# A change to a kernel

A Trainium2 kernel in raw Bass. Each change is traced through the code before it is run; then its result is given, and at the end why.

## The inputs

The reference program's inputs, by name, type and shape:

~~~text
L0_attn_a_x: float32 [2, 1024, 256]
L0_attn_a_Wq: float32 [256, 256]
L0_attn_a_Wk: float32 [256, 64]
L0_attn_a_Wv: float32 [256, 64]
L0_attn_a_Wo: float32 [256, 256]
L0_attn_a_b_out: float32 [256]
L0_attn_b_W_in: float32 [768, 256]
L0_attn_b_b_in: float32 [768]
L0_attn_b_W_out: float32 [256, 256]
L0_attn_b_b_out: float32 [256]
L0_ffn_Wr: float32 [256, 4]
L0_ffn_br: float32 [4]
L0_ffn_Wg: float32 [4, 256, 1024]
L0_ffn_Wu: float32 [4, 256, 1024]
L0_ffn_Wd: float32 [4, 1024, 256]
L1_attn_a_Wq: float32 [256, 256]
L1_attn_a_bq: float32 [256]
L1_attn_a_Wk: float32 [256, 256]
L1_attn_a_bk: float32 [256]
L1_attn_a_Wv: float32 [256, 256]
L1_attn_a_bv: float32 [256]
L1_attn_a_Wo: float32 [256, 256]
L1_attn_a_bo: float32 [256]
L1_attn_b_Wq: float32 [256, 256]
L1_attn_b_bq: float32 [256]
L1_attn_b_Wk: float32 [64, 256]
L1_attn_b_bk: float32 [64]
L1_attn_b_Wv: float32 [64, 256]
L1_attn_b_bv: float32 [64]
L1_attn_b_Wo: float32 [256, 256]
L1_attn_b_bo: float32 [256]
L1_ffn_gate_w: float32 [256, 8]
L1_ffn_w_gate: float32 [8, 256, 176]
L1_ffn_w_up: float32 [8, 256, 176]
L1_ffn_w_down: float32 [8, 176, 256]
L1_ffn_sw_gate: float32 [256, 352]
L1_ffn_sw_up: float32 [256, 352]
L1_ffn_sw_down: float32 [352, 256]
~~~

## The kernel

This version passes the check below. Parts that the changes do not touch are left out, as marked.

~~~python
from contextlib import ExitStack
import concourse.bass as bass
from concourse import mybir
ALU = mybir.AluOpType
ACT = mybir.ActivationFunctionType
AX_X = mybir.AxisListType.X
F32 = mybir.dt.float32
BF16 = mybir.dt.bfloat16
U32 = mybir.dt.uint32
P = 128
D = 256
FT = D // P
NB, SEQ = 2, 1024
NTOK = NB * SEQ
NT = NTOK // P
BT = SEQ // P
NG = NT // 4
LN_EPS = 1e-5
L1_TILES = 2 * NT + 8 - 1
RING = 3
O_RING = 5
GQ = 4
QK_COLS = D + D // GQ
NEG = -1e30
COLS = [(half, j) for half in range(2) for j in range(4 * half + 4)]
STEPS = [(i, j, c) for c, (half, j) in enumerate(COLS) for i in range(max(j, 4 * half), 4 * half + 4)]
LAST_STEP = [max(s for s, step in enumerate(STEPS) if step[2] == c) for c in range(len(COLS))]
MAX_STEPS = [(0, i, h) for i in range(4) for h in (0, 2)] + [(1, i, h) for i in range(4, 8) for h in range(GQ)]
SLOTS = 3
ST_BANKS, ACC_BANK = (4, 5, 7), 6
P_RING = 4
PARTS = 5
P_AT = 16384
RING_UNIT = len(MAX_STEPS) + 4
class Order:
    def __init__(self, max_at, turn_max1, turn_out1, turn_out0, turn_max0, values_at, acc_out1, acc_out0, own_at=()):
        self.max_at, self.own_at = max_at, own_at
        self.turn_max1, self.turn_out1, self.turn_out0, self.turn_max0 = turn_max1, turn_out1, turn_out0, turn_max0
        self.values_at, self.acc_out1, self.acc_out0 = values_at, acc_out1, acc_out0
    def maxima(self, s):
        return [k for k, at in enumerate(self.max_at) if at == s]
    def own_maxima(self, s):
        return [k for k, at in enumerate(self.own_at, len(MAX_STEPS) - len(self.own_at)) if at == s]
    def values(self, s):
        return [(at // len(STEPS), col) for col, at in enumerate(self.values_at) if at % len(STEPS) == s]
VALUES_8 = [8, 11, 14, 15, 18, 25, 28, 30, 34, 35, 36, 38]
VALUES_16 = [9, 10, 11, 16, 18, 23, 27, 29, 33, 35, 36, 37]
ORDERS = {
    8: (Order([5, 7, 8, 8, 8, 8, 9, 10, 12, 14, 15, 15, 17, 18, 20, 24, 25, 26, 27, 29, 30, 31, 33, 35],
              5, None, 22, 19, VALUES_8, 2, 15, [0, 1, 1, 1, 1, 1, 1, 1, 2, 5, 5, 5]),
        Order([0, 1, 1, 3, 4, 7, 8, 9, 10, 13, 14, 15, 16, 18, 19, 20, 23, 25, 26, 28, 29, 31, 33, 35],
              2, 5, 22, 30, VALUES_8, 2, 15)),
    16: (Order([7, 9, 9, 9, 9, 10, 10, 11, 12, 13, 16, 17, 18, 22, 23, 24, 26, 27, 28, 29, 30, 31, 34, 35],
               7, None, 19, 20, VALUES_16, 6, 15, [0, 0, 0, 0, 1, 1, 2, 4, 5, 6, 7, 7]),
         Order([0, 1, 1, 3, 4, 5, 7, 9, 10, 10, 11, 12, 13, 17, 17, 19, 23, 26, 27, 28, 28, 31, 33, 34],
               2, 20, 24, 15, VALUES_16, 6, 15)),
}
SPLIT_AT = {8: 7, 16: 9}
class Core:
    def __init__(self, nc, ctx):
        self.nc, self.ctx, self.shared, self.counted = nc, ctx, {}, {}
        self.x = self.sb("x_res", [P, NT, D], F32)
        self.yn = self.sb("y_norm", [P, NT, D], F32)
        self.yt = self.sb("y_t", [P, FT, NTOK], F32)
        self.cx_pad = self.sb("ctx", [P, NT * D + D], F32)
        self.cx = self.cx_pad[:, 0:NT * D]
        self.stats = self.sb("ln_stats", [P, NT, 6], F32)
        self.mv = self.sb("ln_mv", [P, NT, 2], F32)
        self.rstd = self.sb("ln_rstd", [P, NT], F32)
        self.vareps = self.sb("ln_vareps", [P, NT], F32)
        self.mhalf = self.sb("minus_half", [P, NT], F32)
        self.half = self.sb("plus_half", [P, NT], F32)
        self.identf = self.sb("identf", [P, P], F32)
        self.identb = self.sb("identb", [P, P], BF16)
        self.minus = self.sb("minus_identb", [P, P], BF16)
        self.region = {"w": self.sb("region_w", [P, 24576], F32), "a": self.sb("region_a", [P, 11450], F32)}
        self.psum = ctx.enter_context(nc.psum_tensor("psum", [P, 8, 512], F32))
        self.bank = [self.psum[:, i, :] for i in range(8)]
        self.tokens = nc.dram_tensor("token_rows", [P + NTOK, D], F32, kind="Internal").ap()
# ... lines 80 to 85 stand in the diff
            held = self.sb(f"router_{w.name}", [P, (FT + 1) * e], F32)
            to_w, to_b = held[:, 0:FT * e].rearrange("p (f e) -> p f e", f=FT), held[:, FT * e:]
            self.router_loads.append((to_w, w.rearrange("(f p) e -> p f e", p=P)))
            if bias is not None:
                self.router_loads.append((to_b, bias.partition_broadcast(P)))
            self.routers[w.name] = to_w, to_b
        return self.routers[w.name]
    def sb(self, name, shape, dt):
        return self.ctx.enter_context(self.nc.sbuf_tensor(name, shape, dt))
    def sem(self, name):
        return self.ctx.enter_context(self.nc.semaphore(name))
    def shared_sem(self, name):
        if name not in self.shared:
            self.shared[name] = self.sem(name)
        return self.shared[name]
class Carve:
    def __init__(self, region, at=0):
        self.region, self.at = region, at
    def take(self, free, dt=F32, parts=P):
        n = 1
        for f in free:
            n *= f
        words = n if dt == F32 else (n + 1) // 2
        v = self.region[0:parts, self.at:self.at + words]
        self.at += words
        assert self.at <= self.region.shape[1], self.at
        if dt != F32:
            v = v.bitcast(dt)
        if len(free) == 2:
            v = v.rearrange("p (a b) -> p a b", a=free[0])
        if len(free) == 3:
            v = v.rearrange("p (a b c) -> p a b c", a=free[0], b=free[1])
        return v
def over(ap, axis, n):
    shape = list(ap.shape)
    return ap.unsqueeze(axis).to_broadcast(shape[:axis] + [n] + shape[axis:])
class Counted:
    def __init__(self, sem, base):
        self.sem, self.base = sem, base
    def at(self, n):
        return n + self.base if self.base else n
class Stage:
    def count(self, c, kind, **totals):
        counted = []
        for name, total in totals.items():
            key = f"{kind}_{name}"
            sem, base = c.counted.get(key) or (c.sem(key), 0)
            counted.append(Counted(sem, base))
            c.counted[key] = (sem, base + total)
        return counted
    next_norm, turns_next_norm, pairs_of_next = None, False, False
    def finish_vector(self, dve, n): pass
    def tile_done(self, dve, t): pass
    def before_turn(self, pe, g): pass
    def behind_copies(self, act, g): pass
    def products_free(self, pe): pass
    def before_pair(self, dve, n): pass
    def sync(self, sp): pass
    def gpsimd(self, pool): pass
    def scalar(self, act): pass
    def tensor(self, pe): pass
    def vector(self, dve): pass
class Start(Stage):
    def __init__(self, c, x, identf, identb):
        self.c, self.x_dram, self.identf, self.identb = c, x, identf, identb
        self.x_in = [c.sem(f"x_in{g}") for g in range(NG)]
        self.const_in = c.sem("const_in")
        self.consts = c.sem("consts_set")
        self.minus_set = c.sem("minus_set")
        self.zeros = c.cx_pad[:, NT * D:NT * D + D]
    def sync(self, sp):
        c = self.c
        x = self.x_dram.rearrange("b (t p) d -> p (b t) d", p=P)
        for g in range(NG):
            sp.dma_start(c.x[:, 4 * g:4 * g + 4, :], x[:, 4 * g:4 * g + 4, :]).then_inc(self.x_in[g], 16)
        sp.dma_start(c.identf[:, :], self.identf).then_inc(self.const_in, 16)
        sp.dma_start(c.identb[:, :], self.identb).then_inc(self.const_in, 16)
# ... lines 163 to 166 left out
        sp.wait_ge(self.consts, 3)
        sp.dma_start(c.tokens[0:P, :], self.zeros).then_inc(c.zeros_out, 16)
    def gpsimd(self, pool):
        c = self.c
        pool.memset(c.mhalf[:, :], -0.5).then_inc(self.consts, 1)
        pool.memset(c.half[:, :], 0.5).then_inc(self.consts, 1)
        pool.memset(self.zeros, 0.0).then_inc(self.consts, 1)
        pool.wait_ge(self.consts, 3)
    def finish_vector(self, dve, n):
        dve.wait_ge(self.x_in[n // 2], 16)
    def scalar(self, act):
        act.wait_ge(self.const_in, 32)
        act.activation(self.c.minus[:, :], self.c.identb[:, :], ACT.Copy, scale=-1.0).then_inc(self.minus_set, 1)
    def tensor(self, pe):
        pe.wait_ge(self.const_in, 32)
        pe.wait_ge(self.minus_set, 1)
class LayerNorm(Stage):
    def __init__(self, c, k, before):
        self.c, self.k, self.before = c, k, before
        self.stat = c.shared_sem("ln_stat")
        self.aggr = c.shared_sem("ln_aggr")
        self.veps = c.shared_sem("ln_veps")
        self.rstd = c.shared_sem("ln_rstd")
        self.norm = c.shared_sem("ln_norm")
        self.turned = c.shared_sem("ln_turned")
        self.yt0 = c.shared_sem("ln_yt0")
        self.yt1 = c.shared_sem("ln_yt1")
        self.yt1_last = c.shared_sem("ln_yt1_last")
        before.next_norm = self
        self.early = None
    def ready(self, eng, g):
        last = g == NG - 1
        eng.wait_ge(self.yt0, NG * self.k + g + 1)
        eng.wait_ge(self.yt1, (NG - 1) * self.k + (g if last else g + 1))
        if last:
            eng.wait_ge(self.yt1_last, self.k + 1)
    def normed(self, eng, t):
        eng.wait_ge(self.norm, NT * self.k + t + 1)
    def vector(self, dve):
        c, k = self.c, self.k
        if not self.before.pairs_of_next:
            for n in range(NT // 2):
                self.pair(dve, n)
        self.normalize(dve, NT // 2 - 1)
        dve.wait_ge(self.turned, FT * NG * (k + 1))
        dve.tensor_copy(c.yt[:, 1, 512 * (NG - 1):], self.bank(NG - 1, 1)[:, :]).then_inc(self.yt1_last, 1)
    def pair(self, dve, n):
        c, k = self.c, self.k
        self.before.finish_vector(dve, n)
        for t in (2 * n, 2 * n + 1):
            self.before.tile_done(dve, t)
            dve.bn_stats(c.stats[:, t, :], c.x[:, t, :]).then_inc(self.stat, 1)
        for t in (2 * n, 2 * n + 1):
            dve.wait_ge(self.stat, NT * k + t + 1)
            dve.bn_aggr(c.mv[:, t, :], c.stats[:, t, :]).then_inc(self.aggr, 1)
        if n:
            self.normalize(dve, n - 1)
    def normalize(self, dve, n):
        c, k = self.c, self.k
        dve.wait_ge(self.rstd, NT // 2 * k + n + 1)
        for t in (2 * n, 2 * n + 1):
            dve.tensor_scalar(c.yn[:, t, :], c.x[:, t, :], c.mv[:, t, 0:1], c.rstd[:, t:t + 1],
                              ALU.subtract, ALU.mult).then_inc(self.norm, 1)
    def gpsimd(self, pool):
        c, k, pairs = self.c, self.k, NT // 2
        for n in range(pairs):
            s = slice(2 * n, 2 * n + 2)
            pool.wait_ge(self.aggr, NT * k + 2 * n + 2)
            pool.tensor_scalar(c.vareps[:, s], c.mv[:, s, 1], LN_EPS, None, ALU.add).then_inc(self.veps, 1)
            pool.wait_ge(self.veps, pairs * k + n + 1)
            pool.tensor_tensor(c.rstd[:, s], c.vareps[:, s], c.mhalf[:, s], ALU.pow).then_inc(self.rstd, 1)
    def bank(self, g, f):
        return self.c.bank[((2, 2, 6, 4)[g] if self.before.pairs_of_next else 4 + 2 * (g % 2)) + f]
    def turn(self, pe, g):
        c, k = self.c, self.k
# ... lines 242 to 247 stand in the diff
                if last >= 0 and q == 0:
                    if f == 0:
                        pe.wait_ge(self.yt0, NG * k + last + 1)
                    else:
                        pe.wait_ge(self.yt1, (NG - 1) * k + last + 1)
                for i in (q, q + 1):
                    mm = pe.transpose(self.bank(g, f)[:, P * i:P * i + P],
                                      c.yn[:, 4 * g + i, P * f:P * f + P], c.identf[:, :])
                if q == 2:
# ... lines 257 to 262 stand in the diff
        c, k = self.c, self.k
        for g in range(NG):
            for f, done in enumerate((self.yt0, self.yt1)[0:2 if g < NG - 1 else 1]):
                act.wait_ge(self.turned, FT * (NG * k + g) + f + 1)
                act.activation(c.yt[:, f, 512 * g:512 * g + 512], self.bank(g, f)[:, :],
                               ACT.Copy).then_inc(done, 1)
            if self.early:
                self.early.behind_copies(act, g)
class Project(Stage):
    turns_next_norm = True
    def __init__(self, c, k, mixer, w):
        self.c, self.k, self.source, self.w, self.before = c, k, mixer.source, w, mixer.finished
        self.products_free = mixer.products_free
        self.before_pair, mixer.project = mixer.before_pair, self
        self.turned = c.shared_sem("project_turned")
        self.ot0 = c.shared_sem("project_ot0")
        self.ot1 = c.shared_sem("project_ot1")
        self.ot1_first = c.shared_sem("project_ot1_first")
        self.prod = c.shared_sem("project_prod")
        self.added = c.shared_sem("project_added")
    def tensor(self, pe):
        c, k = self.c, self.k
        def copied(f, g):
            if f == 0:
                pe.wait_ge(self.ot0, NG * k + g + 1)
            elif g == 0:
                pe.wait_ge(self.ot1_first, k + 1)
            else:
                pe.wait_ge(self.ot1, (NG - 1) * k + g)
        def turn(g):
            self.before(pe, g)
            for f in range(FT):
                if g >= 2:
                    copied(f, g - 2)
                for q in range(4):
                    mm = pe.transpose(c.bank[4 + 2 * (g % 2) + f][:, P * q:P * q + P],
                                      self.source(4 * g + q, f), c.identf[:, :])
                mm.then_inc(self.turned, 1)
        def multiply(g):
            copied(0, g)
            copied(1, g)
            if g == 0:
                self.products_free(pe)
            for q in range(4):
                t = 4 * g + q
                if t >= 4:
                    pe.wait_ge(self.added, NT * k + t - 3)
                for f in range(FT):
                    mm = pe.matmul(c.bank[q][:, 0:D], c.yt[:, f, P * t:P * t + P], self.w(t, f),
                                   start=(f == 0), stop=(f == FT - 1))
                mm.then_inc(self.prod, 1)
        for g in range(NG):
            turn(g)
            if g:
                multiply(g - 1)
        self.next_norm.turn(pe, 0)
        multiply(NG - 1)
        for g in range(1, NG):
            self.next_norm.turn(pe, g)
    def scalar(self, act):
        c, k = self.c, self.k
        for g in range(NG):
            for f, done in enumerate((self.ot0, self.ot1)[0:2 if g else 1]):
                act.wait_ge(self.turned, FT * (NG * k + g) + f + 1)
                act.activation(c.yt[:, f, 512 * g:512 * g + 512], c.bank[4 + 2 * (g % 2) + f][:, :],
                               ACT.Copy).then_inc(done, 1)
    def vector(self, dve):
        c, k = self.c, self.k
        dve.wait_ge(self.turned, FT * (NG * k + 1))
        dve.tensor_copy(c.yt[:, 1, 0:512], c.bank[5][:, :]).then_inc(self.ot1_first, 1)
    def finish_vector(self, dve, n):
        c, k = self.c, self.k
        self.before_pair(dve, n)
        for t in (2 * n, 2 * n + 1):
            dve.wait_ge(self.prod, NT * k + t + 1)
            dve.tensor_tensor(c.x[:, t, :], c.bank[t % 4][:, 0:D], c.x[:, t, :], ALU.add).then_inc(self.added, 1)
# ... lines 339 to 344 left out
class Attention(Stage):
    def __init__(self, c, name, ln, hd, w, wo, tables, bias, bias_out, mask_q, identb, side_loads, late_loads, first_load):
# ... lines 347 to 351 left out
        self.dram = dict(w=w, wo=wo, tables=tables, bias=bias, bias_out=bias_out, mq=mask_q, identb=identb)
# ... lines 353 to 369 left out
        self.kp = [r.take([SEQ], BF16) for _ in range(SLOTS)]
        self.vp = [r.take([BT, 32]) for _ in range(SLOTS)]
        self.mparts = [r.take([4, P], BF16) for _ in range(2)]
        self.mneg = [r.take([4, GQ]) for _ in range(2)]
        self.mrest = [r.take([4, GQ]) for _ in range(2)]
        self.mrows = [r.take([512], BF16) for _ in range(2)]
        self.rden = [r.take([4, GQ]) for _ in range(2)]
# ... lines 377 to 379 left out
        both = r.at
# ... lines 381 to 385 left out
        self.rot = [cx.take([QK_COLS]) for _ in range(2)]
        self.rotb = [cx.take([QK_COLS]) for _ in range(2)]
        self.qk = [cx.take([QK_COLS]) for _ in range(4)]
        self.parts = [at.take([3, 512], BF16) for at in (r, r, r, cx, cx)]
        r = Carve(c.region["a"], both)
        self.acc = [r.take([512]) for _ in range(2)]
        r = Carve(c.region["w"], P_AT)
        self.p = [r.take([GQ, 4, P]) for _ in range(P_RING)]
# ... lines 394 to 466 left out
    def sync(self, sp):
# ... lines 468 to 477 left out
        if self.max_at:
            sp.dma_start(self.mq_low[64:P], d["mq"][0:64, :]).then_inc(self.wo_in.sem, 16)
            sp.dma_start(self.ident_low[64:P], d["identb"][0:64, :]).then_inc(self.wo_in.sem, 16)
# ... lines 481 to 615 left out
    def vector(self, dve):
# ... lines 617 to 622 left out
        def rotate(t):
# ... lines 624 to 628 left out
            cos = over(self.cos[:, bt, :], 1, heads)
# ... lines 630 to 635 left out
            if hd == 8:
                h = hd // 2
                dve.tensor_tensor(aa, z, cos, ALU.mult).then_inc(self.rotm.sem, 1)
                dve.tensor_tensor(bb[:, :, 0:h], z[:, :, h:hd], over(self.sin[:, bt, 0:h], 1, heads),
                                  ALU.mult).then_inc(self.rotm.sem, 1)
                dve.tensor_tensor(bb[:, :, h:hd], z[:, :, 0:h], over(self.sin[:, bt, h:hd], 1, heads),
# ... lines 642 to 672 left out
        def normalize(u, half):
# ... lines 674 to 679 left out
            dve.tensor_tensor(dst.rearrange("p i (h d) -> p i h d", d=hd), z[:, :, :, 0:hd],
                              over(self.rden[half], 3, hd), ALU.mult).then_inc(self.ring_done.sem, 1)
# ... lines 682 to 762 left out
    def tensor(self, pe):
# ... lines 764 to 819 left out
        def max_scores(u, k, slot):
# ... lines 821 to 828 left out
            for b in range(2):
# ... lines 830 to 836 left out
                               skip_group_check=True)
                if diag and self.max_at:
                    pe.matmul(bank[:, n - P:n], self.ident_low[64:P], self.mq_low[64:P], start=False, stop=False,
                              skip_group_check=True)
                    mm = pe.matmul(bank[:, n - 64:n], c.identb[64:P, :], self.mq[64:P, 64:P], start=False, stop=True,
                                   skip_group_check=True)
                elif diag:
                    mm = pe.matmul(bank[:, n - P:n], c.identb[:, :], self.mq, start=False, stop=True,
                                   skip_group_check=True)
            mm.then_inc(self.ring.sem, 1)
        def turn_max(u, half):
            pe.wait_ge(self.m_neg.sem, self.m_neg.at(u * 8 + (4 * half + 4)))
            self.out_of_ring(pe, self.ring_turn_max(u, half) - 2)
            for i in range(4):
                mm = pe.transpose(c.bank[self.turn_max_bank(u, half)].bitcast(BF16)[:, P * i:P * i + P],
                                  self.mparts[half][:, i, :], c.identb[:, :])
            mm.then_inc(self.ring.sem, 1)
        def turn_out(u, half):
            pe.wait_ge(self.acc_out.sem, self.acc_out.at(u * 2 + half + 1))
            self.out_of_ring(pe, self.ring_turn_out(u, half) - 2)
            for i in range(4):
                mm = pe.transpose(c.bank[self.turn_out_bank(u, half)][:, P * i:P * i + P],
                                  self.acc[half][:, P * i:P * i + P], c.identf[:, :])
            mm.then_inc(self.ring.sem, 1)
        def scores(u, s, slot, first):
            i, j, col = STEPS[s]
            if s == 0 and self.max_at:
                pe.wait_ge(self.q_in0.sem, self.q_in0.at((u + 1) * (16 * len(self.terms))))
                pe.wait_ge(self.k_in0.sem, self.k_in0.at((u + 1) * 48))
            if s == 0 or s == 10:
                rows_in = self.m_in[0 if s == 0 else 1]
                pe.wait_ge(rows_in.sem, rows_in.at((u + 1) * 16))
            if not (first and s < 3):
                pe.wait_ge(self.exp.sem, self.exp.at(u * len(STEPS) + (s - 2)))
            bank = c.bank[ST_BANKS[s % 3]]
            mm = pe.matmul(bank[:, :], self.kp[slot][0:self.srows, P * j:P * j + P],
                           self.qp[slot][0:self.srows, :, P * i:P * i + P],
                           start=True, stop=True)
            mm.then_inc(self.st.sem, 1)
        def values(u, col, slot, first):
            half, j = COLS[col]
            if col == 0:
                pe.wait_ge(self.vp_in.sem, self.vp_in.at(u + 1))
            if col == 4 or (col == 0 and not first):
                pe.wait_ge(self.acc_out.sem, self.acc_out.at(u * 2 + (1 if col else 0)))
            pe.wait_ge(self.exp.sem, self.exp.at(u * len(STEPS) + (LAST_STEP[col] + 1)))
            if j >= 4 * half:
                pe.wait_ge(self.masked.sem, self.masked.at(u * BT + (j + 1)))
            lo = max(j - 4 * half, 0)
            for h in range(GQ):
                mm = pe.matmul(c.bank[ACC_BANK][32 * h:32 * h + 32, P * lo:512], self.vp[slot][:, j, :],
                               self.p[col % P_RING][:, h, lo:4, :], start=(j == 0), stop=(j == 4 * half + 3))
            mm.then_inc(self.pv.sem, 1)
        def unit(u, slot, left):
            first = u == 0
            order = self.first_order if first else self.order
            for s in range(len(STEPS)):
                scores(u, s, slot, first)
                for k in order.own_maxima(s):
                    max_scores(u, k, slot)
                if s == order.turn_max1 and first:
                    turn_max(u, 1)
                if left:
                    for k in order.maxima(s):
                        max_scores(u + 1, k, (slot + 1) % SLOTS)
                if s == order.turn_max1 and not first:
                    turn_max(u, 1)
                if s == order.turn_out1:
                    turn_out(u - 1, 1)
                if s == order.turn_out0:
                    turn_out(u, 0)
                if s == order.turn_max0 and left:
                    turn_max(u + 1, 0)
                for late, col in order.values(s):
                    if not late:
# ... lines 912 to 922 stand in the diff
            if at >= len(STEPS):
                values(self.units - 1, col, (self.units - 1) % SLOTS, False)
        turn_out(self.units - 1, 1)
    def source(self, t, f):
        return self.c.cx[:, D * t + P * f:D * t + P * f + P]
    def finished(self, pe, g):
        if g == 0:
            self.out_of_ring(pe, RING_UNIT * self.units - 1)
class Routing(Stage):
    START_AT = -(P - 1) / (2 * P)
    BIG = float(3 << 22)
    def __init__(self, c, kind, ln, experts, top, w, bias, const, carve, **more):
        self.c, self.ln, self.e, self.top, self.dram_w, self.dram_b = c, ln, experts, top, w, bias
        self.tiles = top * NT + experts - 1
        self.const = const
        assert experts * (NT + 1) <= 512 and self.tiles <= L1_TILES
        r, e = carve, experts
        late = Carve(c.region["a"], c.region["a"].shape[1] - top * NT)
        self.weight = [late.take([NT]) for _ in range(top)]
        self.w, self.b = c.router(w, bias)
        t = lambda: r.take([NT, e])
        self.order, self.z, self.pr, self.left, self.eq, self.place = t(), t(), t(), t(), t(), t()
        self.s = r.take([NT])
        self.second = r.take([NT])
        self.total = r.take([NT])
        self.logits = r.take([512])
        self.hitb = r.take([NT, e], BF16)
        self.hit = [t() for _ in range(top)] if top == 2 else [self.hitb]
        self.lower = r.take([P], BF16)
        self.ones = r.take([P], BF16)
        self.edges = r.take([NT])
        self.numbers = r.take([self.tiles])
        self.over_edge = r.take([e - 1, NT])
        self.prefix = [r.take([e // 2 + e]) for _ in range(2)]
        self.starts = self.prefix[(e.bit_length() - 1) % 2][:, e // 2:]
        self.start_rows = r.take([e])
        self.placef = r.take([NT])
        self.past = r.take([self.tiles, e - 1])
        self.ownerf = r.take([self.tiles])
        self.owner = r.take([self.tiles]).bitcast(U32)
        self.steps = 0
        tiles = self.tiles
        self.lane_row = r.take([P], BF16)
        self.lane_col = r.take([1])
        self.first_row = r.take([NT])
        self.numbers_big = r.take([tiles])
        self.tile_big = r.take([NT])
        self.tile_rows = r.take([NT])
        self.lane = [r.take([NT], BF16) for _ in range(top)]
        self.lane_hot = [r.take([NT, P], BF16) for _ in range(top)]
        self.row_parts = [r.take([NT, 3 * tiles], BF16) for _ in range(top)]
        self.in_tile = [parts[:, :, 2 * tiles:3 * tiles] for parts in self.row_parts]
        self.rowf = r.take([tiles])
        self.row_in = r.take([tiles]).bitcast(U32)
        self.row_out = self.row_in
        self.spare_rows = P if top == 1 else O_RING * P
        if top == 2:
            self.row_outf = r.take([tiles])
            self.spare = r.take([tiles])
            self.row_out = r.take([tiles]).bitcast(U32)
        all_steps = (13 if top == 2 else 6) + 4 + (e.bit_length() - 1) + 5 * top + 2 + 2 + (4 if top == 2 else 0)
        ln.early = self
        (self.const_in, self.prod, self.logits_set, self.step, self.shifted, self.exp, self.orders, self.hits, self.before,
         self.owners, self.counters, self.stored, self.hot, self.tile_hot, self.scaled, self.found, self.rows_set) = self.count(
            c, "routing", const_in=64, prod=3, logits_set=2, step=all_steps, shifted=top, exp=top,
            orders=e + (O_RING if top == 2 else 0), hits=1, before=1, owners=1, counters=7, stored=16 * NG, hot=4 * top, tile_hot=2 * top, scaled=top,
            found=1 + top, rows_set=top)
        self.more = self.count(c, kind, **more)
    def sync(self, sp):
        q = self.const
        for dst, src in ((self.lower, q["lower"]), (self.ones, q["ones"]),
                         (self.edges, q["edges"].partition_broadcast(P)),
                         (self.numbers, q["numbers"][0:self.tiles].partition_broadcast(P))):
            sp.dma_start(dst, src).then_inc(self.const_in.sem, 16)
    def rows_of(self, rows, start, g):
# ... lines 998 to 1022 left out
    def multiply_logits(self, pe, g):
        c, e = self.c, self.e
        self.ln.ready(pe, g)
        if g == 0:
            self.w_loaded(pe)
            self.ln.before.done(pe, NG - 1)
        bank = c.bank[2 if g < NG - 1 else 1]
# ... lines 1030 to 1045 left out
    def scalar(self, act):
        c, early = self.c, P * (NG - 1)
        act.wait_ge(self.prod.sem, self.prod.at(1))
        act.activation(self.logits[:, 0:early], c.bank[2][:, 0:early], ACT.Copy).then_inc(self.logits_set.sem, 1)
        act.wait_ge(self.prod.sem, self.prod.at(2))
        act.activation(self.logits[:, early:512], c.bank[1][:, early:512], ACT.Copy).then_inc(self.logits_set.sem, 1)
# ... lines 1052 to 1060 left out
    def choose(self, dve):
        c, e = self.c, self.e
        wide = lambda v: over(v, 2, e)
        by_token = lambda v: over(v, 1, NT)
# ... lines 1065 to 1097 left out
    def count_before(self, pe):
        e, before = self.e, self.c.bank[3]
        pe.wait_ge(self.const_in.sem, self.const_in.at(64))
        pe.wait_ge(self.hits.sem, self.hits.at(1))
        pe.matmul(before[:, 0:NT * e], self.lower, self.hitb.rearrange("p t e -> p (t e)"), start=True, stop=False,
                  skip_group_check=True)
        pe.matmul(before[:, NT * e:NT * e + e], self.ones, self.hitb[:, NT - 1, :], start=False, stop=False,
                  skip_group_check=True)
        for t in range(NT - 1):
            mm = pe.matmul(before[:, e * (t + 1):e * (NT + 1)], self.ones, over(self.hitb[:, t, :], 1, NT - t),
                           start=False, stop=(t == NT - 2), skip_group_check=True)
        mm.then_inc(self.before.sem, 1)
    def count_up(self, pe):
        bank = self.c.bank[0]
# ... lines 1112 to 1116 left out
        bank = self.c.bank[0]
# ... lines 1118 to 1127 left out
    def find_starts(self, dve):
        e, then = self.e, self.then
        before = self.c.bank[3][:, 0:e * (NT + 1)].rearrange("p (t e) -> p t e", e=e)
        dve.wait_ge(self.const_in.sem, self.const_in.at(64))
        dve.wait_ge(self.before.sem, self.before.at(1))
        then(dve, dve.tensor_tensor(self.over_edge, over(before[:, NT, 0:e - 1], 2, NT), over(self.edges, 1, e - 1),
# ... lines 1134 to 1139 left out
        then(dve, dve.tensor_tensor(self.place, before[:, 0:NT, :], over(self.start_rows, 1, NT), ALU.add))
    def place_tokens(self, dve, k):
# ... lines 1142 to 1147 left out
        dve.tensor_tensor(self.in_tile[k], over(self.tile_big, 2, tiles), over(self.numbers_big, 1, NT), ALU.is_equal)\
            .then_inc(self.tile_hot.sem, 1)
        for g in range(NG):
            s = slice(4 * g, 4 * g + 4)
            dve.tensor_tensor(self.lane_hot[k][:, s, :], over(self.lane[k][:, s], 2, P), over(self.lane_row, 1, 4),
                              ALU.is_equal).then_inc(self.hot.sem, 1)
            if g == 0:
                dve.wait_ge(self.tile_hot.sem, self.tile_hot.at(2 * k + 1))
                dve.tensor_tensor(self.row_parts[k][:, :, 0:tiles], self.in_tile[k], over(self.first_row, 2, tiles),
# ... lines 1157 to 1187 left out
    def find_owners(self, dve):
        then = self.then
        then(dve, dve.tensor_tensor(self.past, over(self.numbers, 2, self.e - 1),
                                    over(self.starts[:, 1:self.e], 1, self.tiles), ALU.is_ge))
# ... lines 1192 to 1196 left out
        pool.wait_ge(self.rows_set.sem, self.rows_set.at(1))
    def gather(self, pool, k, y, done):
        pool.indirect_dma_start(y, None, self.c.tokens[:, :],
                                bass.IndirectOffsetOnAxis(ap=self.row_in[:, k:k + 1], axis=0)).then_inc(done.sem, 16)
    def scatter(self, pool, k, o, done):
        pool.indirect_dma_start(self.c.answers[0:self.spare_rows + self.top * NTOK, :],
                                bass.IndirectOffsetOnAxis(ap=self.row_out[:, k:k + 1], axis=0), o, None)\
            .then_inc(done.sem, 16)
    def shared_done(self, dve, n): pass
    def finish_vector(self, dve, n):
        c, g = self.c, n // 2
        self.shared_done(dve, n)
        dve.wait_ge(self.gathered[g].sem, self.gathered[g].at(16 * self.top))
        for k, done in enumerate(self.added):
            for t in (2 * n, 2 * n + 1):
                if k:
                    dve.wait_ge(self.added[k - 1].sem, self.added[k - 1].at(t + 1))
                dve.scalar_tensor_tensor(out=c.x[:, t, :], in0=self.back[k][:, t, :], scalar=self.weight[k][:, t:t + 1],
                                         in1=c.x[:, t, :], op0=ALU.mult, op1=ALU.add).then_inc(done.sem, 1)
    def tile_done(self, dve, t):
        dve.wait_ge(self.added[-1].sem, self.added[-1].at(t + 1))
    def done(self, eng, g):
        eng.wait_ge(self.added[-1].sem, self.added[-1].at(4 * g + 4))
    def tile_owner(self, pe, k):
        return pe.value_load(self.owner[0:1, bass.ds(k, 1)], min_val=0, max_val=self.e - 1)
class Routed(Routing):
    def __init__(self, c, ln, experts, weights, w, bias, const, carve):
        tiles = NT + experts - 1
        super().__init__(
            c, "routed", ln, experts, 1, w, bias, const, carve, y_in=16 * tiles, y_turned=tiles, y_set=tiles,
            gprod=2 * tiles, uprod=2 * tiles, silu=2 * tiles, h_done=2 * tiles, gate_copied=tiles, up_copied=tiles, down=tiles, o_set=tiles, o_out=16 * tiles, gathered0=16, gathered1=16, gathered2=16,
            gathered3=16, added=NT)
        (self.y_in, self.y_turned, self.y_set, self.gprod, self.uprod, self.silu, self.h_done,
         self.gate_copied, self.up_copied, self.down, self.o_set, self.o_out, g0, g1, g2, g3, added) = self.more
        gathered = [g0, g1, g2, g3]
        self.gathered, self.added, self.back = gathered, [added], [c.yn]
        self.weights, self.hidden = weights, weights.hidden // experts
        self.wg, self.wu = weights.wg, weights.wu
        self.wd = weights.wd.rearrange("p j d -> p (j d)")
        assert self.hidden == 1024
        r = carve
        self.y = r.take([D])
        self.yt = r.take([FT, P])
        self.g = r.take([self.hidden])
        self.h = [r.take([self.hidden // P, P]) for _ in range(2)]
        yn = c.yn.rearrange("p t d -> p (t d)")
        self.gate, self.upper = ([Carve(own, at).take([FT, self.hidden]) for own in (c.cx, yn)]
                                 for at in (0, FT * self.hidden))
        self.o = r.take([D])
        self.row_bank = c.bank[1]
    def sync(self, sp):
        super().sync(sp)
        c = self.c
        self.store_tokens(sp)
        self.load_results(sp)
    def gpsimd(self, pool):
        super().gpsimd(pool)
        def store(k):
            pool.wait_ge(self.o_set.sem, self.o_set.at(k + 1))
            self.scatter(pool, k, self.o, self.o_out)
        self.rows_ready(pool)
        self.gather(pool, 0, self.y, self.y_in)
        for k in range(self.tiles):
            if k + 1 < self.tiles:
                pool.wait_ge(self.y_turned.sem, self.y_turned.at(k + 1))
                self.gather(pool, k + 1, self.y, self.y_in)
            if k:
                store(k - 1)
        store(self.tiles - 1)
        self.region_free(pool)
    def places_read(self, eng):
        eng.wait_ge(self.stored.sem, self.stored.at(16 * NG))
    def region_free(self, eng):
        eng.wait_ge(self.o_out.sem, self.o_out.at(16 * self.tiles))
    def tensor(self, pe):
# ... lines 1272 to 1279 stand in the diff
            pe.wait_ge(self.y_in.sem, self.y_in.at(16 * (k + 1)))
            for f in range(FT):
                mm = pe.transpose(c.bank[6][:, P * f:P * f + P], self.y[:, P * f:P * f + P], c.identf[:, :])
            mm.then_inc(self.y_turned.sem, 1)
        owner = {}
        def up(k):
            pe.wait_ge(self.y_set.sem, self.y_set.at(k + 1))
            for half in range(2):
                if k:
                    pe.wait_ge(self.h_done.sem, self.h_done.at(2 * k - 1 + half))
                for w, copied, bank, done in ((self.gate[k % 2], self.gate_copied, c.bank[half], self.gprod),
                                              (self.upper[k % 2], self.up_copied, c.bank[2 + half], self.uprod)):
                    if half == 0:
                        pe.wait_ge(copied.sem, copied.at(k + 1))
                    for q in range(4):
                        for f in range(FT):
                            mm = pe.matmul(bank[:, P * q:P * q + P],
                                           w[:, f, 512 * half + P * q:512 * half + P * q + P],
                                           self.yt[:, f, :], start=(f == 0), stop=(f == FT - 1))
                    mm.then_inc(done.sem, 1)
        def down(k):
            own = owner.pop(k)
            pe.wait_ge(self.h_done.sem, self.h_done.at(2 * k + 2))
            if k:
                pe.wait_ge(self.o_set.sem, self.o_set.at(k))
            last = self.hidden // P - 1
            for j in range(last + 1):
                mm = pe.matmul(c.bank[7][:, 0:D], self.h[k % 2][:, j, :],
                               self.wd[:, bass.ds((own * (last + 1) + j) * D, D)], start=(j == 0), stop=(j == last))
            mm.then_inc(self.down.sem, 1)
        turn_y(0)
        owner[0] = self.tile_owner(pe, 0)
        for k in range(self.tiles):
            up(k)
            if k + 1 < self.tiles:
                turn_y(k + 1)
                owner[k + 1] = self.tile_owner(pe, k + 1)
            if k:
                down(k - 1)
        down(self.tiles - 1)
    def scalar(self, act):
        super().scalar(act)
        c = self.c
        self.scale_lanes(act, 0)
        def out(k):
            act.wait_ge(self.down.sem, self.down.at(k + 1))
            if k:
                act.wait_ge(self.o_out.sem, self.o_out.at(16 * k))
            act.activation(self.o, c.bank[7][:, 0:D], ACT.Copy).then_inc(self.o_set.sem, 1)
        def copy_gate(k):
            own = self.tile_owner(act, k)
            if k >= 2:
                act.wait_ge(self.gprod.sem, self.gprod.at(2 * k - 2))
            act.activation(self.gate[k % 2], self.wg[:, :, bass.ds(own * self.hidden, self.hidden)], ACT.Copy)\
                .then_inc(self.gate_copied.sem, 1)
        self.weights.wait(act)
        act.wait_ge(self.owners.sem, self.owners.at(1))
        self.places_read(act)
        for k in range(2):
            copy_gate(k)
        for k in range(self.tiles):
            if k >= 1 and k + 1 < self.tiles:
                copy_gate(k + 1)
            for half in range(2):
                act.wait_ge(self.gprod.sem, self.gprod.at(2 * k + half + 1))
                if k:
                    act.wait_ge(self.h_done.sem, self.h_done.at(2 * k - 1 + half))
                act.activation(self.g[:, 512 * half:512 * half + 512], c.bank[half][:, :], ACT.Silu)\
                    .then_inc(self.silu.sem, 1)
            if k:
                out(k - 1)
        out(self.tiles - 1)
    def vector(self, dve):
        c = self.c
        self.set_counters(dve)
# ... lines 1355 to 1388 left out
class TopTwo(Routing):
    turns_next_norm, pairs_of_next = True, True
    def __init__(self, c, ln, experts, weights, w, const, carve):
# ... lines 1392 to 1409 left out
        take = lambda free: [r.take(free) for _ in range(RING)]
# ... lines 1411 to 1413 left out
        self.sg = [r.take([512]) for _ in range(2)]
        self.sh = [r.take([512]) for _ in range(3)]
        self.o = [r.take([D]) for _ in range(O_RING)]
# ... lines 1417 to 1657 left out
class KeyedSum(Stage):
    def __init__(self, c, name, ln, w, bias, cos, sin, wo, bias_out):
# ... lines 1660 to 1669 left out
        self.ws = [cx.take([FT, D]) for _ in range(NB)]
        self.squares = cx.take([D])
        self.ta = [r.take([2, P]) for _ in range(2)]
# ... lines 1673 to 1676 left out
        (self.w_in, self.prod, self.lin, self.v_done, self.cosm, self.sinm, self.rot, self.square, self.root,
         self.norm_step, self.kv, self.sums, self.scaled, self.xy, self.biased) = (
            c.sem(f"{name}_{n}") for n in
# ... lines 1680 to 1754 left out
    def vector(self, dve):
# ... lines 1756 to 1761 left out
        for t in range(NT):
# ... lines 1763 to 1776 left out
            dve.tensor_tensor(a, z, over(self.cos[:, bt, :], 1, 2), ALU.mult).then_inc(self.cosm, 1)
            pair, bp = (y.rearrange("p m (n e) -> p m n e", e=2) for y in (z, b))
            for e in range(2):
                dve.tensor_tensor(bp[:, :, :, e], pair[:, :, :, 1 - e], over(sin[:, :, e], 1, 2), ALU.mult)\
# ... lines 1781 to 1807 left out
class LinearAttention(Stage):
    HEAD = 16
    EPS = 1e-6
    def __init__(self, c, name, ln, wq, wkv, bq, bkv, wo, bo, decay, block, member, at):
# ... lines 1812 to 1823 left out
        self.kt = [r.take([D]) for _ in range(2)]
        self.nh = P // self.HEAD
        self.bd = [r.take([FT, P + self.nh]) for _ in range(NB)]
        self.den = [r.take([2, FT * self.nh]) for _ in range(2)]
        self.rden = [r.take([2, FT * self.nh]) for _ in range(2)]
        self.eps = r.take([BT])
        self.k = r.take([NT, D])
        ln.early = self
# ... lines 1832 to 1834 left out
        (self.w_in, self.qprod, self.q_done, self.kvprod, self.k_lin, self.v_done, self.k_done, self.one,
         self.sums, self.bd_done, self.outp, self.den_step, self.o_done, self.biased) = (
            c.sem(f"{name}_{n}") for n in
# ... lines 1838 to 1914 left out
    def vector(self, dve):
# ... lines 1916 to 1939 left out
        for n in range(NT // 2):
            den, rden = self.den[n % 2], self.rden[n % 2]
            both = c.psum[:, 2 * (n % 2):2 * (n % 2) + 2, 0:FT * (P + nh)].rearrange("p n (f e) -> p n f e", f=FT)
            eps = over(self.eps[:, 2 * n % BT:2 * n % BT + 2], 2, FT * nh)
# ... lines 1944 to 1951 left out
            for i in range(2):
                t = 2 * n + i
                dve.tensor_tensor(c.cx[:, D * t:D * t + D].rearrange("p (f h e) -> p f h e", f=FT, h=nh),
                                  both[:, i, :, 0:P].rearrange("p f (h e) -> p f h e", h=nh),
                                  over(rden[:, i, :].rearrange("p (f h) -> p f h", f=FT), 3, self.HEAD),
# ... lines 1957 to 2025 left out
class Finish(Stage):
    def __init__(self, c, out, before):
        self.c, self.out, self.before, self.out_done = c, out, before, c.sem("out_done")
        before.next_norm = self
    def pair(self, dve, n):
        self.before.finish_vector(dve, n)
    def turn(self, pe, g): pass
    def sync(self, sp):
        out = self.out.rearrange("b (t p) d -> p (b t) d", p=P)
        for g in range(NG):
            self.before.done(sp, g)
            sp.dma_start(out[:, 4 * g:4 * g + 4, :], self.c.x[:, 4 * g:4 * g + 4, :]).then_inc(self.out_done, 16)
        sp.wait_ge(self.out_done, 16 * NG)
def build(nc, t, out):
    with ExitStack() as ctx:
        c = Core(nc, ctx)
        start = Start(c, t["x"], t["identf"], t["identb"])
# ... lines 2043 to 2059 left out
        def attention(name, hd, w, wo, tables, bias, bias_out, side_loads=(), late_loads=(), first_load=None):
            ln = begin(name)
            a = Attention(c, name, ln, hd, t[w], t[wo], (t[tables + "_cos"], t[tables + "_sin"]), t[bias], t[bias_out],
                          t["mask_q"], t["identb"], side_loads, late_loads, first_load)
# ... lines 2064 to 2105 left out
        def _(sp):
# ... lines 2107 to 2109 left out
        def _(pool):
# ... lines 2111 to 2113 left out
        def _(act):
# ... lines 2115 to 2117 left out
        def _(pe):
# ... lines 2119 to 2121 left out
        def _(dve):
            for s in stages:
                s.vector(dve)
def constants():
# ... lines 2126 to 2147 left out
    out["identb"] = np.eye(P, dtype=f).astype(bf)
# ... lines 2149 to 2189 left out
~~~

## The check

Each version is built for the chip and then run in the instruction-level simulator with its race detector on. The run must end, and the outputs must be finite and agree with the reference within bounds. A version can fail by a data race, a semaphore race, a deadlock, NaN or inf, wrong values, a read of memory that it has not written, or a refusal by the build. The simulator fills memory that was never written with NaN and refuses most reads of bytes that still belong to an earlier tile. The race detector takes semaphore waits and drains, with what follows from them, as order. Queue order serves between TensorE's matmuls and transposes, except in the row-tile case below; on another engine it does not order a compute instruction's write after an earlier compute instruction's read, whatever the distance. It also counts as data races, when nothing orders them, two engines on one PSUM bank and 32-partition quadrant, reads included; two matmuls from different row tiles of one tiling mode into one bank and quadrant; and two Pool instructions in which different Q7 cores both read or both write the same 16 partitions, the cores being counted from each operand's start partition. A wait on an engine's compute instruction covers its earlier compute instructions. Most reads of SBUF or PSUM bytes last written under another tensor's name are refused, padding included.

## Change 1, to the kernel above

~~~diff
--- before.py
+++ after.py
@@ -80,6 +80,9 @@
         self.answers = nc.dram_tensor("answer_rows", [O_RING * P + 2 * NTOK, D], F32, kind="Internal").ap()
         self.zeros_out = self.sem("zeros_out")
         self.router_in, self.router_loads, self.routers = self.sem("router_in"), [], {}
+    def warm(self, pe, bank, n):
+        for _ in range(n):
+            pe.matmul(self.bank[bank][:, :], self.identb[:, :], over(self.identb[:, :], 1, 4), start=True, stop=True)
     def router(self, w, bias):
         if w.name not in self.routers:
             e = w.shape[1]
@@ -242,6 +245,8 @@
         if self.early:
             self.early.before_turn(pe, g)
         for q in (0, 2):
+            if k and not self.before.turns_next_norm and (g or q):
+                c.warm(pe, 3, 2 if self.early and g > 1 else 5)
             self.normed(pe, 4 * g + q + 1)
             for f in range(FT):
                 last = g - (2 if g > 1 else 1 if self.before.pairs_of_next else 2)
@@ -257,6 +262,8 @@
                     mm.then_inc(self.turned, 1)
     def tensor(self, pe):
         if not self.before.turns_next_norm:
+            if self.k:
+                self.c.warm(pe, 3, 40)
             for g in range(NG):
                 self.turn(pe, g)
     def scalar(self, act):
@@ -912,11 +919,15 @@
                         values(u, col, slot, first)
                     elif not first:
                         values(u - 1, col, (slot - 1) % SLOTS, False)
+        c.warm(pe, 7, 16)
         for k in range(8):
             max_scores(0, k, 0)
+            c.warm(pe, 7, 2)
+        c.warm(pe, 7, 8)
         turn_max(0, 0)
         for k in range(8, 12):
             max_scores(0, k, 0)
+            c.warm(pe, 7, 1)
         pe.wait_ge(self.part3.sem, self.part3.at(3 * NG))
         self.each_unit(unit)
         for col, at in enumerate(self.order.values_at):
@@ -1272,8 +1283,11 @@
         self.count_up(pe)
         super().tensor(pe)
         c = self.c
+        c.warm(pe, 4, 8)
         self.count_before(pe)
+        c.warm(pe, 4, 14)
         self.invert(pe, 0)
+        c.warm(pe, 4, 16)
         self.weights.wait(pe)
         pe.wait_ge(self.owners.sem, self.owners.at(1))
         def turn_y(k):
~~~

### Trace

1. Hunks in order.
 - Hunk 1: `Core.warm(pe, bank, n)` issues n matmuls. Stationary is `identb`, moving is `over(identb, 1, 4)`, output is the whole `bank`, with `start=True, stop=True`. No semaphore.
 - Hunk 2: `LayerNorm.turn` adds 2 or 5 warms into bank 3 ahead of `normed`, if `k and not turns_next_norm and (g or q)`.
 - Hunk 3: `LayerNorm.tensor` adds 40 warms into bank 3 if `k`.
 - Hunk 4: `Attention.tensor` adds 16, 8×2, 8 and 4×1 warms into bank 7 around the opening `max_scores` and `turn_max`.
 - Hunk 5: `Routed.tensor` adds 8, 14 and 16 warms into bank 4 around `count_before` and `invert`.

2. Are the operands legal? `identb` is `[128, 128]` BF16, so `over(..., 1, 4)` is `[128, 4, 128]`, with step 0 in the middle dim and partitions still in dim 0. That gives 512 moving columns and 512 fp32 outputs, which is 2048 bytes, exactly one bank. The two-dimensional output beside a three-dimensional moving operand is the form that `count_before` uses with `over(self.hitb[:, t, :], 1, NT - t)`. Both operands are bf16 in SBUF and the output is fp32 in PSUM. The Trainium skill's PSUM page allows 512 fp32 columns per matmul. Legal.

3. Who writes `identb`? `Start.sync` loads it with `.then_inc(self.const_in, 16)`, beside `identf`. `Start.tensor` opens with `pe.wait_ge(self.const_in, 32)`, which needs both loads. Every warm belongs to a later stage: `LayerNorm` has `if k`, and the others follow at least one norm. No printed line writes `identb` again. The name is the same, so the bytes are defined and ordered.

4. Could an added instruction disturb a count? `warm` has no `then_inc` and discards its result. Every `mm.then_inc` still stands on its own `mm`: in `turn`, the warm precedes the transposes, and `mm` is assigned by them afterwards. In Attention each `mm` is local to a helper. No semaphore value changes, and no wait is added, so no cycle of waits is added.

5. Hunk 3, bank 3. The condition needs a predecessor without `turns_next_norm`. `Project` and `TopTwo` set it True; `Start` has it False but its norm has k = 0; `Routed` inherits False. So `Routed` is the printed predecessor.
 Its `up(k)` writes `c.bank[2 + half]`, hence bank 3 for half 1. Is a Vector read of it still open at the 40 warms? The last PE work is `down(self.tiles - 1)`, which waits `self.h_done.at(2 * k + 2)`, that is, every half of every tile. The reader's lines are left out. But `up` rewrites bank 3 behind `h_done.at(2 * k - 1 + half)`: for k = 1, half 1 that is 2, the second half of tile 0. So `h_done` is the release of this bank.
 The earlier readers of `before` in bank 3 (`find_starts`, the `place` add) lead through `owners` or precede the same Vector chain, and `up(0)` already rewrote the bank. The 40 warms are behind all of them.

6. Hunk 2, bank 3 inside the turns. After `Routed`, `pairs_of_next` is False, so `bank(g, f)` is `4 + 2 * (g % 2) + f`. First trip g = 0, q = 0: no warm. g = 0, q = 2: five warms into bank 3 while banks 4 and 5 are being filled. g = 1: banks 6 and 7. g = 3, q = 2: two or five warms, again in bank 3. The ACT copies and the Vector copy of `bank(3, 1)` read only 4 to 7. No transpose result is overwritten.

7. Does `early` work use bank 3 at the same time? `self.early.before_turn(pe, g)` runs just ahead of the warms, and `behind_copies` reads on ACT. For Routing the printed `multiply_logits` uses `2 if g < NG - 1 else 1`, which is not 3.
 `LinearAttention` also sets `ln.early = self`, and its `before_turn` is left out. Its printed later reads take `c.psum[:, 2 * (n % 2):2 * (n % 2) + 2, ...]`, banks 0 to 3, but these come in its main vector phase. Whether its early products sit in bank 3, and whether it follows a `Routed`, is unseen. The printed lines show no conflict; this remains an exposure.

8. Hunk 5, bank 4. `count_up` takes bank 0, logits banks 2 and 1, `count_before` bank 3, `row_bank` is bank 1, `turn_y` bank 6, `up` banks 0 to 3, `down` bank 7. Nothing printed in `Routed` reads or writes bank 4.
 The preceding norm did: its g = 2, f = 0 block is in bank 4 (or its g = 3 block, if `pairs_of_next`), copied by ACT with `yt0`. `multiply_logits(pe, 3)` calls `self.ln.ready(pe, 3)`, which waits `yt0 >= NG*k + 4` and so covers both cases. Its call sites are left out, but ACT's second logits read needs the products of group 3, and `count_before` needs `hits`. The first eight warms come after `super().tensor(pe)`, the natural place for group 3.

9. Hunk 4, bank 7 against earlier stages. The preceding norm left `bank(3, 1)` = 7 read by Vector, ending in `yt1_last`. With `pairs_of_next`, bank 7 is the g = 2, f = 1 block, ended by `yt1`. `ready(pe, 3)` waits for both, and the projection of the last token group needs it before any maximum; that part (764 to 819) is left out.

10. Hunk 4, bank 7 against Attention itself. Scores take `ST_BANKS` (4, 5, 7) and values bank 6; all are issued after the warms. The first three scores skip the `exp` wait, so `part3.at(3 * NG)` = 12 stands ahead of them. Does it protect bank 7, in which case the warms come too early? It covers three pieces per group of 512 tokens. `QK_COLS` = 320 columns does make three transposed pieces, which would fit three banks. Which banks they use is left out, so no printed reader puts bank 7 under that wait.

11. Neighbours in the new bank 7 sequence. Score s = 2 is PE after PE in bank 7, with `kp[slot][0:self.srows]` starting at row 0 as the warm does, so not two row tiles of one mode. The half-array matmuls from row 64 go to the max ring's own bank. `start=True` on the score clears and overwrites the warm's data, so no value leaks.

12. Weighing. Legality, initialisation and counts close. Banks 3 and 4 close against the printed readers through `h_done.at(2 * k + 2)` and `yt0`. The riskiest new access is the bank 7 warm ahead of the `part3` wait, followed by bank 3 beside a LinearAttention `early`; a PSUM race is the fault either would give. The printed lines order bank 7 through the norm's `yt1_last` (or `yt1`, with `pairs_of_next`) and show no other reader in Attention, so the forecast is a pass, with a PSUM race as the alternative.

Verdict before the run: it passes the check (chance of passing: 70 in 100).

### Result

The version failed with a data race.

~~~text
PsumBankConflict: PSUM bank conflict (core 0): Activation READ(psum) and the earlier PE WRITE(psum) both use PSUM bank 7, partitions 0-31, and nothing orders them: the earlier instruction is PE instruction #152 and engine Activation is only synchronized with PE instructions through #136.
Prior Instruction I-8247 :  PE Matmult out=[dt.float32@psum_set+3584:[[4096, 128], [1, 512]]] in=[dt.bfloat16@identb_set:[[128, 128], [0, 4], [1, 128]], dt.bfloat16@identb_set:[[128, 128], [1, 128]]] start_tensor_calc=True stop_tensor_calc=True tile_size=(128, 128) tile_position=(0, 0) 
Current Instruction I-3486 : ACT Activation wait:S[attn_less2]>=12 out=[dt.bfloat16@region_a_set+15936:[[22900, 64], [1, 512]]] in=[dt.float32@psum_set+3584:[[4096, 64], [1, 512]], 0, 1, 0] func=ActivationFunctionType.Copy  update:S[attn_part3]++1
~~~

## Trying a fix

The message sets an Activation read of PSUM bank 7, partitions 0-31, against PE instruction #152, a warm; Activation has followed PE only through #136. The read takes 64 partitions, waits for `attn_less2` >= 12 and raises `attn_part3`, so it is the last of 3 * NG = 12 pieces. PE waits for `part3.at(3 * NG)` only before `each_unit`, but every `c.warm(pe, 7, ...)` of hunk 4 stands above that wait. A repair needs a released bank. Moving the wait up could deadlock, since the twelfth piece likely follows opening maxima on another engine. Forty warms (16 + 8 * 2 + 8) fit behind `out_of_ring` in the opening `turn_max`, in the bank its transposes overwrite; the last four fit in bank 7 after the wait. The bank 3 and 4 warms show no such reader.

~~~diff
--- before.py
+++ after.py
@@ -855,4 +855,6 @@
             pe.wait_ge(self.m_neg.sem, self.m_neg.at(u * 8 + (4 * half + 4)))
             self.out_of_ring(pe, self.ring_turn_max(u, half) - 2)
+            if u == 0 and half == 0:
+                c.warm(pe, self.turn_max_bank(u, half), 40)
             for i in range(4):
                 mm = pe.transpose(c.bank[self.turn_max_bank(u, half)].bitcast(BF16)[:, P * i:P * i + P],
@@ -920,14 +922,11 @@
                     elif not first:
                         values(u - 1, col, (slot - 1) % SLOTS, False)
-        c.warm(pe, 7, 16)
         for k in range(8):
             max_scores(0, k, 0)
-            c.warm(pe, 7, 2)
-        c.warm(pe, 7, 8)
         turn_max(0, 0)
         for k in range(8, 12):
             max_scores(0, k, 0)
-            c.warm(pe, 7, 1)
         pe.wait_ge(self.part3.sem, self.part3.at(3 * NG))
+        c.warm(pe, 7, 4)
         self.each_unit(unit)
         for col, at in enumerate(self.order.values_at):
~~~

No warm touches bank 7 before `part3` reaches 12, and the first score with s = 2 already relies on that wait for the same bank. The forty others write where the transposes may write, before them and in PE order. Counts and waits stay as they were. What remains is a second fault that this one hid, most likely bank 3 warms beside the left-out `before_turn` of `LinearAttention`; a pass is still the likelier end. Chance of passing: 82 in 100.

The patched version passed the check.

The pass bears out the bank 7 cause, though the patched version was not run on a chip. It is a cure: no wait is added and all 44 warms stay, but none runs before or among the first eight opening maxima, or among the last four, any more; the forty in `turn_max` stand between these two groups. "The bank its transposes overwrite" is too wide: four bf16 transposes cover 1024 of its 2048 bytes. What `out_of_ring` releases and whether moving the wait could deadlock rest on left-out lines.

## Why change 1 failed

A PSUM bank may take no TensorE write in a 32-partition quadrant until TensorE is ordered after the pending reads of that bank and quadrant on another engine. Before the change, the `part3` wait stood ahead of the first score in that bank. The Trainium skill's PSUM page says that such a write and a ScalarE read at once raise `PSUM_COLLISION` with wrong data. Even without overlap, a warm that ran first would replace data still to be read.

The trace in hindsight. Step 10 went wrong. It asked the right question, noted three pieces per group, and closed it with "no printed reader puts bank 7 under that wait". An unseen reader was taken as no reader, although the wait itself was printed.

The position of the wait pointed to the answer. The first scores skip the `exp` wait (`if not (first and s < 3)`) and go to `ST_BANKS` = 4, 5, 7, so the `part3` wait is the guard printed for bank 7's first score. The change put 44 warms (16 + 16 + 8 + 4) ahead of it.

Step 11 checked the row tiles and that no warm value leaks into a score; it did not ask whether a warm destroys a value still to be read. It also put the matmuls from row 64 in "the max ring's own bank", although the lines that choose that bank are left out. Step 12 named the bank 7 warm as the riskiest access, and then forecast a pass on step 10's ground. Step 9 stopped at the norm's reads of bank 7. The exposure named in step 7, bank 3 beside a `LinearAttention` early stage, is also in the patched version, which met no conflict there.

To carry over. When dummy matmuls are added into a PSUM bank ahead of an existing wait, find which bank writes after that wait have no other guard; if the dummy's bank is among them, treat the wait as that bank's release and the dummy as unordered, unless the lines show what else orders it against the bank's readers.
